# Attention stage: the schedule of the per-chunk PSUM products on TensorE and of their accumulation into ACC on VectorE, across the group steps

A Trainium2 kernel in raw Bass, reviewed for correctness before it was run.

## The reference

~~~python
import numpy as np
import jax
import jax.numpy as jnp
def _softmax(x, axis=-1):
    return jax.nn.softmax(x, axis=axis)
def _gelu(x):
    return jax.nn.gelu(x, approximate=True)
def _silu(x):
    return jax.nn.silu(x)
def _sigmoid(x):
    return jax.nn.sigmoid(x)
def _layernorm(x, axis=-1, eps=1e-05):
    m = jnp.mean(x, axis=axis, keepdims=True)
    v = jnp.var(x, axis=axis, keepdims=True)
    return (x - m) / jnp.sqrt(v + eps)
def _scatter_add(tgt, idx, src, axis=0):
    return tgt.at[idx].add(src)
def _segment_sum(src, seg, n):
    return jax.ops.segment_sum(src, seg, n)
kernel_name = 'mk_gnn_preln_d2_gnn_r16_206b36'
def setup_inputs(seed: int=0):
    np.random.seed(seed)
    _w = jnp.asarray
    def _rec_inputs():
        import jax
        import jax.numpy as jnp
        _gk = jax.random.key(seed)
        x = -0.0003713 + 1 * jax.random.normal(jax.random.fold_in(_gk, 1), (6250, 128), jnp.float32)
        src = jax.random.randint(jax.random.fold_in(_gk, 2), (200000,), 0, 6250, jnp.int32)
        dst = jnp.minimum((6250 * jax.random.uniform(jax.random.fold_in(_gk, 3), (200000,)) ** 2.0).astype(jnp.int32), 99999)
        _o = jnp.argsort(dst, stable=True)
        src = src[_o]
        dst = dst[_o]
        edge_attr_16 = 0.000196303 + 1.00016 * jax.random.normal(jax.random.fold_in(_gk, 11), (200000, 16), jnp.float32)
        return (x, src, dst, edge_attr_16)
    x, src, dst, edge_attr_16 = _rec_inputs()
    def _L0_gnn_setup():
        import jax, jax.numpy as jnp
        import numpy as np
        N_NODES = 6250
        LN_EPS = 1e-05
        def _mean_aggregate(h, src, dst):
            msgs = h[src]
            summed = jax.ops.segment_sum(msgs, dst, num_segments=N_NODES)
            cnt = jax.ops.segment_sum(jnp.ones_like(dst, dtype=h.dtype), dst, num_segments=N_NODES)
            return summed / jnp.maximum(cnt, 1.0)[:, None]
        def _sage_conv(h, src, dst, W_l, W_r, b):
            agg = _mean_aggregate(h, src, dst)
            return agg @ W_l.T + h @ W_r.T + b
        key = jax.random.key(seed)
        ks = jax.random.split(key, 10)
        d_in, d_hid, d_out = (128, 256, 128)
        n_edges = 100000
        x = jax.random.normal(ks[0], (N_NODES, d_in), dtype=jnp.float32)
        edge_index = jax.random.randint(ks[1], (2, n_edges), 0, N_NODES, dtype=jnp.int32)
        s1 = 1.0 / np.sqrt(d_in)
        s2 = 1.0 / np.sqrt(d_hid)
        return {'x': x, 'edge_index': edge_index, 'W1l': jax.random.uniform(ks[2], (d_hid, d_in), jnp.float32, -s1, s1), 'W1r': jax.random.uniform(ks[3], (d_hid, d_in), jnp.float32, -s1, s1), 'b1': jnp.zeros((d_hid,), jnp.float32), 'W2l': jax.random.uniform(ks[4], (d_out, d_hid), jnp.float32, -s2, s2), 'W2r': jax.random.uniform(ks[5], (d_out, d_hid), jnp.float32, -s2, s2), 'b2': jnp.zeros((d_out,), jnp.float32), 'gamma': jnp.ones((d_out,), jnp.float32), 'beta': jnp.zeros((d_out,), jnp.float32)}
    _L0_gnn_all = _L0_gnn_setup()
    _L0_gnn_in = {k: v for k, v in _L0_gnn_all.items() if k in ('W1l', 'W1r', 'b1', 'W2l', 'W2r', 'b2', 'gamma', 'beta')}
    del _L0_gnn_all
    def _L1_gnn_setup():
        import jax, jax.numpy as jnp
        import numpy as np
        NEG_SLOPE = 0.2
        def _gat_edge_forward(x, edge_index, edge_attr, W, W_edge, att_src, att_dst, att_edge, bias):
            N = x.shape[0]
            H, C = att_src.shape
            src, dst = (edge_index[0], edge_index[1])
            ones = jnp.ones((edge_attr.shape[0],), dtype=x.dtype)
            cnt = jax.ops.segment_sum(ones, dst, num_segments=N)
            attr_sum = jax.ops.segment_sum(edge_attr, dst, num_segments=N)
            loop_attr = attr_sum / jnp.maximum(cnt, 1.0)[:, None]
            loop_idx = jnp.arange(N, dtype=edge_index.dtype)
            src_all = jnp.concatenate([src, loop_idx])
            dst_all = jnp.concatenate([dst, loop_idx])
            attr_all = jnp.concatenate([edge_attr, loop_attr], axis=0)
            x_l = (x @ W).reshape(N, H, C)
            a_src = jnp.einsum('nhc,hc->nh', x_l, att_src)
            a_dst = jnp.einsum('nhc,hc->nh', x_l, att_dst)
            e = (attr_all @ W_edge).reshape(-1, H, C)
            a_edge = jnp.einsum('ehc,hc->eh', e, att_edge)
            logits = jax.nn.leaky_relu(a_src[src_all] + a_dst[dst_all] + a_edge, NEG_SLOPE)
            m = jax.ops.segment_max(logits, dst_all, num_segments=N)
            p = jnp.exp(logits - m[dst_all])
            denom = jax.ops.segment_sum(p, dst_all, num_segments=N)
            alpha = p / denom[dst_all]
            msgs = alpha[:, :, None] * x_l[src_all]
            out = jax.ops.segment_sum(msgs, dst_all, num_segments=N)
            return out.reshape(N, H * C) + bias
        key = jax.random.key(seed)
        ks = jax.random.split(key, 8)
        N, E, DIN, EDIM, H, C = (6250, 100000, 128, 16, 4, 32)
        s = 1.0 / np.sqrt(DIN)
        return {'x': jax.random.normal(ks[0], (N, DIN), jnp.float32), 'edge_index': jax.random.randint(ks[1], (2, E), 0, N, jnp.int64), 'edge_attr': jax.random.normal(ks[2], (E, EDIM), jnp.float32), 'W': jax.random.normal(ks[3], (DIN, H * C), jnp.float32) * s, 'W_edge': jax.random.normal(ks[4], (EDIM, H * C), jnp.float32) * (1.0 / np.sqrt(EDIM)), 'att_src': jax.random.normal(ks[5], (H, C), jnp.float32) * 0.1, 'att_dst': jax.random.normal(ks[6], (H, C), jnp.float32) * 0.1, 'att_edge': jax.random.normal(ks[7], (H, C), jnp.float32) * 0.1, 'bias': jnp.zeros((H * C,), jnp.float32)}
    _L1_gnn_all = _L1_gnn_setup()
    _L1_gnn_in = {k: v for k, v in _L1_gnn_all.items() if k in ('W', 'W_edge', 'att_src', 'att_dst', 'att_edge', 'bias')}
    del _L1_gnn_all
    return {'x': x, 'src': src, 'dst': dst, 'edge_attr_16': edge_attr_16, 'L0_gnn_W1l': _L0_gnn_in['W1l'], 'L0_gnn_W1r': _L0_gnn_in['W1r'], 'L0_gnn_b1': _L0_gnn_in['b1'], 'L0_gnn_W2l': _L0_gnn_in['W2l'], 'L0_gnn_W2r': _L0_gnn_in['W2r'], 'L0_gnn_b2': _L0_gnn_in['b2'], 'L0_gnn_gamma': _L0_gnn_in['gamma'], 'L0_gnn_beta': _L0_gnn_in['beta'], 'L1_gnn_W': _L1_gnn_in['W'], 'L1_gnn_W_edge': _L1_gnn_in['W_edge'], 'L1_gnn_att_src': _L1_gnn_in['att_src'], 'L1_gnn_att_dst': _L1_gnn_in['att_dst'], 'L1_gnn_att_edge': _L1_gnn_in['att_edge'], 'L1_gnn_bias': _L1_gnn_in['bias']}
def reference(x, src, dst, edge_attr_16, L0_gnn_W1l, L0_gnn_W1r, L0_gnn_b1, L0_gnn_W2l, L0_gnn_W2r, L0_gnn_b2, L0_gnn_gamma, L0_gnn_beta, L1_gnn_W, L1_gnn_W_edge, L1_gnn_att_src, L1_gnn_att_dst, L1_gnn_att_edge, L1_gnn_bias):
    import jax
    import jax.numpy as jnp
    def _L0_gnn_ref(x, edge_index, W1l, W1r, b1, W2l, W2r, b2, gamma, beta):
        import jax, jax.numpy as jnp
        import numpy as np
        N_NODES = 6250
        LN_EPS = 1e-05
        def _mean_aggregate(h, src, dst):
            msgs = h[src]
            summed = jax.ops.segment_sum(msgs, dst, num_segments=N_NODES)
            cnt = jax.ops.segment_sum(jnp.ones_like(dst, dtype=h.dtype), dst, num_segments=N_NODES)
            return summed / jnp.maximum(cnt, 1.0)[:, None]
        def _sage_conv(h, src, dst, W_l, W_r, b):
            agg = _mean_aggregate(h, src, dst)
            return agg @ W_l.T + h @ W_r.T + b
        src, dst = (edge_index[0], edge_index[1])
        h = jax.nn.relu(_sage_conv(x, src, dst, W1l, W1r, b1))
        h = _sage_conv(h, src, dst, W2l, W2r, b2)
        h = h + x
        mu = jnp.mean(h, axis=-1, keepdims=True)
        var = jnp.mean(jnp.square(h - mu), axis=-1, keepdims=True)
        return (h - mu) * jax.lax.rsqrt(var + LN_EPS) * gamma + beta
    def _L1_gnn_ref(x, edge_index, edge_attr, W, W_edge, att_src, att_dst, att_edge, bias):
        import jax, jax.numpy as jnp
        import numpy as np
        NEG_SLOPE = 0.2
        def _gat_edge_forward(x, edge_index, edge_attr, W, W_edge, att_src, att_dst, att_edge, bias):
            N = x.shape[0]
            H, C = att_src.shape
            src, dst = (edge_index[0], edge_index[1])
            ones = jnp.ones((edge_attr.shape[0],), dtype=x.dtype)
            cnt = jax.ops.segment_sum(ones, dst, num_segments=N)
            attr_sum = jax.ops.segment_sum(edge_attr, dst, num_segments=N)
            loop_attr = attr_sum / jnp.maximum(cnt, 1.0)[:, None]
            loop_idx = jnp.arange(N, dtype=edge_index.dtype)
            src_all = jnp.concatenate([src, loop_idx])
            dst_all = jnp.concatenate([dst, loop_idx])
            attr_all = jnp.concatenate([edge_attr, loop_attr], axis=0)
            x_l = (x @ W).reshape(N, H, C)
            a_src = jnp.einsum('nhc,hc->nh', x_l, att_src)
            a_dst = jnp.einsum('nhc,hc->nh', x_l, att_dst)
            e = (attr_all @ W_edge).reshape(-1, H, C)
            a_edge = jnp.einsum('ehc,hc->eh', e, att_edge)
            logits = jax.nn.leaky_relu(a_src[src_all] + a_dst[dst_all] + a_edge, NEG_SLOPE)
            m = jax.ops.segment_max(logits, dst_all, num_segments=N)
            p = jnp.exp(logits - m[dst_all])
            denom = jax.ops.segment_sum(p, dst_all, num_segments=N)
            alpha = p / denom[dst_all]
            msgs = alpha[:, :, None] * x_l[src_all]
            out = jax.ops.segment_sum(msgs, dst_all, num_segments=N)
            return out.reshape(N, H * C) + bias
        return _gat_edge_forward(x, edge_index, edge_attr, W, W_edge, att_src, att_dst, att_edge, bias)
    edge_index = jnp.stack([src, dst])
    h = jnp.maximum(_layernorm(x, axis=-1), 0.0)
    x = x + _L0_gnn_ref(h, edge_index, L0_gnn_W1l, L0_gnn_W1r, L0_gnn_b1, L0_gnn_W2l, L0_gnn_W2r, L0_gnn_b2, L0_gnn_gamma, L0_gnn_beta)
    h = jnp.maximum(_layernorm(x, axis=-1), 0.0)
    x = x + _L1_gnn_ref(h, edge_index, edge_attr_16, L1_gnn_W, L1_gnn_W_edge, L1_gnn_att_src, L1_gnn_att_dst, L1_gnn_att_edge, L1_gnn_bias)
    return x
_drawn_inputs = setup_inputs
def setup_inputs(seed=0):
    import zlib
    import numpy as np
    out = dict(_drawn_inputs(seed))
    spreads = {'L0_gnn_b1': (0.0, 0.1),
     'L0_gnn_b2': (0.0, 0.1),
     'L0_gnn_gamma': (1.0, 0.2),
     'L0_gnn_beta': (0.0, 0.1),
     'L1_gnn_bias': (0.0, 0.1)}
    factors = {'L1_gnn_att_dst': 14.77}
    for name, (base, spread) in spreads.items():
        noise = np.random.default_rng([zlib.crc32(name.encode()), seed]).standard_normal(out[name].shape)
        drawn = base * np.exp(spread * noise) if base else spread * noise
        out[name] = jnp.asarray(drawn.astype(out[name].dtype))
    for name, factor in factors.items():
        out[name] = (out[name] * factor).astype(out[name].dtype)
    return out
~~~

## The kernel before

This version passed the check below.

Parts that the change does not touch are left out, as marked.

~~~python
import itertools
from contextlib import ExitStack
import concourse.bass as bass
import numpy as np
from concourse import mybir
from concourse.alu_op_type import AluOpType as ALU
F32 = mybir.dt.float32
I32 = mybir.dt.int32
BF16 = mybir.dt.bfloat16
I16 = mybir.dt.int16
F32R = mybir.dt.float32r
ACT = mybir.ActivationFunctionType
AX = mybir.AxisListType
DVE_ONLY = (mybir.EngineType.DVE,)
P = 128
N_NODES, D = 6250, 128
N_EDGES, D_EDGE = 200000, 16
D_HID = 256
HEADS, C_HEAD = 4, 32
N_BLK = -(-N_NODES // P)
QUAD = 4
NB = -(-N_BLK // QUAD) * QUAD
TAIL = N_NODES - (N_BLK - 1) * P
J = 15
TRI = 3
NT = J // TRI
MAX_CHUNKS = (N_EDGES + N_BLK * (P - 1)) // P
N_GRP = 2 * -(-MAX_CHUNKS // (2 * J))
KC = -(-N_GRP * J // P)
NK = KC * P
assert NK >= (N_GRP + 1) * J
E_PAD = KC * P * P
SENTINEL = 16384
HW = C_HEAD + 1
XW = HEADS * HW
MW = XW + 2 * HEADS
BIG = float(2.0 ** 100)
EPS = 1e-5
SLOPE = 0.2
EP, ES = 125, 32
E_STEPS = N_EDGES // (EP * ES)
assert E_STEPS * EP * ES == N_EDGES
E_FIRST = 26
E_REST = E_STEPS - E_FIRST
NOV = -(-(N_EDGES // P) // P)
NSL = N_BLK + NOV
assert NSL % 2 == 0 and N_BLK % 7 == 0
NG = N_BLK // 7
NPR = -(-N_BLK // 2)
UN_S, UNITS = 16, P // 16
N_BF = 18
N_FR = N_BLK + N_BLK % 2 - N_BF
NV = N_BLK * P
C_BF, C_FR = 28, N_BLK - 28
C_CAST = [range(28, 35), range(35, 42), range(42, 49)]
C_AT = (1, 3, 5)
assert C_BF % 7 == 0 and C_FR == 7 * len(C_CAST)
PAST_ROW = 256.0
# ... lines 59 to 62 left out
class Chain:
    def __init__(self, eng, semaphore, i=None, per=0):
        self.eng, self.semaphore, self.i, self.per, self.n = eng, semaphore, i, per, 0
    def count(self):
        return self.n if self.i is None else self.i * self.per + self.n
    def mark(self, ins):
        ins.then_inc(self.semaphore, 1)
# ... lines 70 to 72 left out
    def link(self, ins, alone=False):
        self.mark(ins)
        if alone:
            hold(self.eng, self.semaphore, self.count())
        else:
            self.join()
    def end(self):
# ... lines 80 to 94 left out
def build(nc, x, src, dst, edge_attr, W1l, W1r, b1, W2l, W2r, b2, gamma, beta,
          W, W_edge, att_src, att_dst, att_edge, bias, out):
    with ExitStack() as top:
        stages = []
        used, stale, kinds = [], [], {}
        def sb(name, shape, dt=F32, at=top):
            return at.enter_context(nc.sbuf_tensor(f"{name}_{len(stages)}", shape, dt))
        def ps(name, shape, at):
            return at.enter_context(nc.psum_tensor(f"{name}_{len(stages)}", shape, F32))
        def sem(name, at, gathers=False):
            for n in itertools.count():
                h = at.enter_context(nc.semaphore(f"{name}_{len(stages)}" + n * "_"))
# ... lines 107 to 110 left out
        s_pq = top.enter_context(nc.semaphore("p_q"))
        kinds[s_pq.num] = True
        s_src = [top.enter_context(nc.semaphore(f"row_g{u}")) for u in range(4)]
        for h in s_src:
            kinds[h.num] = True
        src_pad = nc.dram_tensor("src_pad", [E_PAD], I32).ap()
        dst_pad = nc.dram_tensor("dst_pad", [E_PAD], I32).ap()
        ae_tab = nc.dram_tensor("ae_tab", [N_EDGES * HEADS + 4 * P * HEADS], F32).ap()
        s_tab = nc.dram_tensor("s_tab", [NOV * P + NV, 4], F32).ap()
        r_tab = nc.dram_tensor("r_tab", [NOV * P + P, D], F32).ap()
        ae_t = nc.dram_tensor("ae_t", [P, HEADS, NK], F32).ap()
        rel_tab = nc.dram_tensor("rel_tab", [NK, P], BF16).ap()
        blk_tab = nc.dram_tensor("blk_tab", [1, NK], I16).ap()
        a_tab = nc.dram_tensor("a_tab", [NSL, P, N_BLK * P], BF16).ap()
        x_keep = nc.dram_tensor("x_keep", [P, NB, D], F32).ap()
        x_tab = nc.dram_tensor("x_tab", [NV, XW], F32).ap()
        RCNT = sb("RCNT", [P, NB])
        NOEDGE = sb("NOEDGE", [P, NB])
        ADST = sb("ADST", [P, NB, HEADS])
        SELF = sb("SELF", [P, NB, HEADS])
        tables_at = nc.sbuf_base
        SRC = sb("SRC", [P, NK], I16)
        REL = sb("REL", [P, NK], BF16)
        KEY = sb("KEY", [P, NK])
        LAST = sb("LAST", [P, NK], BF16)
        LINK = sb("LINK", [1, NK], BF16)
        WHOLE = sb("WHOLE", [1, NK], BF16)
        OHB = sb("OHB", [P, NK], BF16)
# ... lines 139 to 144 left out
        AE = sb("AE", [P, HEADS, NK])
        XS = ExitStack()
        ones = sb("ones", [P, P], F32, XS)
        SUMS = sb("SUMS", [P, NB, D], F32, XS)
        WT = sb("WT", [P, 3 * QUAD * D], F32, XS)
        W1T = WT[:, 0:2 * D_HID].rearrange("p (a b) -> p a b", a=2)
        W2T = WT[:, 2 * D_HID:2 * D_HID + 4 * D].rearrange("p (m l o) -> p m l o", m=2, l=2)
        WX = sb("WX", [P, XW + HEADS], F32, XS)
        BD = sb("BD", [P, 8, HEADS], F32, XS)
# ... lines 154 to 157 left out
        H = sb("H", [P, NB, XW], F32, XS)
        lastp = sb("lastp", [P, 1], F32, XS)
        MB = sb("MB", [P, HEADS, D_EDGE], F32, XS)
        OVG_I = sb("OVG_I", [P, N_BLK], I32, XS)
        DFREE = sb("DFREE", [P, NOV, P], I16, XS)
        DCOL = sb("DCOL", [P, NOV], F32, XS)
        START = sb("START", [P, N_BLK + 1], F32, XS)
        flat_a = AE[:].rearrange("p h k -> p (h k)")
        flat_c = SUMS[:].rearrange("p b f -> p (b f)")
        CS = ExitStack()
        identb = sb("identb", [P, P], BF16, CS)
        EKI = sb("EKI", [P, NPR + NOV], I32, CS)
        LEN = sb("LEN", [P, NPR + NOV], F32, CS)
        SECOND = sb("SECOND", [P, NPR], F32, CS)
        VAL = sb("VAL", [P, N_BLK, 4], F32, CS)
        OVI = sb("OVI", [P, N_BLK], I32, CS)
        SPL = sb("SPL", [P, C_BF, 3, D], BF16, CS)
        CPR = sb("CPR", [P, C_FR, 2, D], F32R, CS)
# ... lines 176 to 191 left out
        def front(at, block):
# ... lines 193 to 233 left out
            X = flat_c[:, 0:NB * D].rearrange("p (b f) -> p b f", b=NB)
            zr = sb("zr", [P, 4 * P], F32, at)
            BROW = flat_a[:, 0:NV].bitcast(I32).rearrange("p (b e) -> p b e", e=P)
            ae_o = flat_a[:, NV:NV + 3 * P].rearrange("p (u e) -> p u e", u=3)
            pieces = SPL[:].rearrange("p b s f -> p (b s f)")
            OHA = pieces[:, 0:KC * P].rearrange("p (c n) -> p c n", c=KC)
            OHB_ = pieces[:, KC * P:KC * (P + N_BLK)].rearrange("p (c n) -> p c n", c=KC)
# ... lines 241 to 255 left out
            HIST = sb("HIST", [P, N_BLK], F32, at)
            S1 = sb("S1", [P, P], F32, at)
            S2 = sb("S2", [P, P], F32, at)
            EV = sb("EV", [P, P], F32, at)
            OD = sb("OD", [P, P], F32, at)
# ... lines 261 to 265 left out
            NXT = sb("NXT", [P, N_BLK], F32, at)
# ... lines 267 to 274 left out
            BC = sb("BC", [P, 7, P], BF16, at)
# ... lines 276 to 280 left out
            TOT = sb("TOT", [P, N_BLK], F32, at)
            INC = sb("INC", [P, N_BLK], F32, at)
# ... lines 283 to 310 left out
            AHEAD = 22
# ... lines 312 to 374 left out
            def _(act):
# ... lines 376 to 410 left out
                def second(k):
                    act.wait_ge(s_rs, k + 1)
                    q = slice(7 * k, 7 * k + 7)
                    if 7 * k < C_BF:
                        act.copy(SPL[:, q, 1], X[:, q]).then_inc(s_h2, 1)
                    else:
                        act.copy(CPR[:, 7 * k - C_BF:7 * k - C_BF + 7, 0], X[:, q]).then_inc(s_h2, 1)
                more(8)
# ... lines 419 to 423 left out
                for k in range(NG):
# ... lines 425 to 427 left out
                    if 7 * k < C_BF:
                        last.then_inc(s_h1, 1)
                        act.wait_ge(s_h1, 2 * k + 1)
                        act.copy(SPL[:, q, 0], H[:, q, 0:D]).then_inc(s_h1, 1)
                    else:
                        last.then_inc(s_h1, 2)
                    more(2)
# ... lines 435 to 499 left out
            def _(dve):
# ... lines 501 to 561 left out
                def residual(k):
                    q = slice(7 * k, 7 * k + 7)
                    dve.wait_ge(s_h1, 2 * k + 2)
                    if 7 * k < C_BF:
                        dve.tensor_tensor(X[:, q], H[:, q, 0:D], SPL[:, q, 0], ALU.subtract).then_inc(s_rs, 1)
                    else:
                        dve.tensor_scalar(X[:, q].bitcast(I32), H[:, q, 0:D].bitcast(I32), 12, 12,
                                          ALU.arith_shift_right, ALU.logical_shift_left).then_inc(s_rs, 1)
                def lowest(k):
                    q = slice(7 * k, 7 * k + 7)
                    if 7 * k < C_BF:
                        dve.wait_ge(s_h2, k + 1)
                        dve.tensor_tensor(SPL[:, q, 2], X[:, q], SPL[:, q, 1], ALU.subtract)
                    else:
                        dve.wait_ge(s_rs, k + 1)
                        dve.tensor_tensor(CPR[:, 7 * k - C_BF:7 * k - C_BF + 7, 1], H[:, q, 0:D], X[:, q], ALU.subtract)
# ... lines 578 to 607 left out
                NX = psx[:, 192:192 + N_BLK]
# ... lines 609 to 661 left out
        def count_sums(at, block):
# ... lines 663 to 694 left out
            KB = sb("KB", [P, 2, 2 * P], BF16, at)
            ODD = N_BLK + N_BLK % 2
            RING = 3
            col_h = ioh[:].rearrange("p a b -> p (a b)")
            LH = sb("LH", [P, 2, 2, P, 2], BF16, at)
            iol = sb("iol", [P, P], BF16, at)
            OHL = sb("OHL", [P, RING, 2 * UN_S, P], BF16, at)
            ohh_at = tables_at + C_FR * P * 4
            assert ohh_at % 32 == 0 and ohh_at + RING * 2 * UN_S * ODD * 2 <= tables_end
            OHH = nc.alloc_sbuf_tensor_at("OHH_c", [P, RING, 2 * UN_S * ODD], BF16, offset=ohh_at)
            R = sb("R", [P, 2, D], F32, at)
            RP = sb("RP", [P, 2, D], F32, at)
            SAME = sb("SAME", [P, 2, 2, P], F32, at)
            OVG = sb("OVG", [P, 2, QUAD, D], F32, at)
            TT = OVG[0:NOV, 0].rearrange("t b f -> t (b f)")
            SCN = OVG[0:NOV, 1]
            LM = sb("LM", [NOV, 4], F32, at)
            LT = sb("LT", [4, NOV], F32, at)
            CX = sb("CX", [4, NOV], F32, at)
            CR = sb("CR", [NOV, 4], F32, at)
# ... lines 715 to 718 left out
            psT = at.enter_context(nc.psum_tensor("psT", [P, 1024], BF16))
            A = [flat_tile(0), flat_tile(1)]
            assert tables_at + C_FR * P * 4 <= tables_end
            AR = nc.alloc_sbuf_tensor_at("AR_c", [P, C_FR, P], F32R, offset=tables_at)
# ... lines 723 to 734 left out
            for i, t in enumerate(order):
                if t >= N_BLK or t % 2 == 0:
                    fetched.append(t // 2 if t < N_BLK else NPR + t - N_BLK)
                    first.append(i)
                    last.append(i)
                last[-1] = i
                of.append(len(fetched) - 1)
            NQ = NB // QUAD
            BEHIND = place[NSL - 1] + 7
# ... lines 744 to 747 left out
            def _(sp):
                for i, t in enumerate(order):
                    sp.wait_ge(s_ev, UNITS * (i + 1))
                    sp.dma_start(a_tab[t].rearrange("p (h s) -> p h s", h=N_BLK), A[i % 2]).then_inc(s_sv[i % 2], 16)
                    o = order[i - 3] - N_BLK if i >= 3 else -1
                    if o >= 0:
                        sp.wait_ge(s_rp, o + 1)
# ... lines 755 to 840 left out
            def _(pe):
# ... lines 842 to 848 left out
                def counts(i, u):
# ... lines 850 to 852 left out
                    if n >= 2:
                        pe.wait_ge(s_ev, n - 1)
                    w, step = (2 * N_BLK, 2 * N_BLK) if order[i] < N_BLK else (N_BLK, ODD)
                    many = UN_S * N_BLK // w
                    for c in range(many):
# ... lines 858 to 922 left out
            def _(dve):
                c = Chain(dve, own)
                def keys(f):
# ... lines 926 to 933 left out
                    if t < NPR:
                        dve.scalar_tensor_tensor(KB[:, f % 2, P:], rowi[:], SECOND[:, t:t + 1], hi_i[:],
                                                 ALU.is_ge, ALU.add).then_inc(s_kb, 1)
                    else:
                        dve.tensor_copy(KB[:, f % 2, P:], hi_i[:]).then_inc(s_kb, 1)
                    dve.wait_ge(s_kb, f + 1)
                def one_hots(i, u):
# ... lines 941 to 946 left out
                    pairs = order[i] < N_BLK
                    k, w = (UN_S, 2 * N_BLK) if pairs else (2 * UN_S, ODD)
                    apart = 2 if pairs else 1
                    q = LH[:, f % 2, :, UN_S * u + order[i] % apart:UN_S * (u + 2):apart]
                    def one_hot(out, key, columns, w):
# ... lines 952 to 957 left out
                def rows(i):
                    t = order[i]
                    if t < N_BLK:
                        to = SUMS[:, t, 0:D]
                    else:
                        o = t - N_BLK
                        to = R[:, o % 2]
# ... lines 965 to 1046 left out
        FS_ = ExitStack()
        SPB = sb("SPB", [P, N_BF, 3, D], BF16, FS_)
        SPR = sb("SPR", [P, N_FR, 2, D], F32R, FS_)
        def hidden(at, block):
            PAIR = 2
            NP2 = -(-N_BLK // PAIR)
            HU = 4
# ... lines 1054 to 1066 left out
            TT = sb("TT", [P, 2, 2 * PAIR * D], F32, at)
            HID = sb("HID", [P, 2, 2, PAIR * P], F32, at)
# ... lines 1069 to 1224 left out
        ADDED = 10
        def product_and_norm(at, block):
            NQ = NB // QUAD
            WA = XW + HEADS
# ... lines 1229 to 1278 left out
            A = [flat_tile(0), flat_tile(1)]
            HALF = (N_BLK + 1) // 2
# ... lines 1281 to 1288 left out
            GE = sb("GE", [N_BLK, P], F32, at)
            BK = sb("BK", [P, P], F32, at)
# ... lines 1291 to 1293 left out
            RELR = rows3[:, 0].bitcast(BF16)[:, 0:P]
# ... lines 1295 to 1298 left out
            AR = sb("AR", [P, 3, 8, P], F32R, at)
            KL = sb("KL", [1, 2, P + 1], F32, at)
            psg = ps("psg", [P, 512], at)
            R = sb("R", [P, 2, D], F32, at)
            RP = sb("RP", [P, 2, D], F32, at)
            SAME = sb("SAME", [P, 2, 2, P], F32, at)
            OVG = sb("OVG", [P, 2, QUAD, D], F32, at)
            X = WT[:].rearrange("p (t b f) -> p t b f", t=3, b=QUAD)
# ... lines 1307 to 1312 left out
            U = sb("U", [P, QUAD, D], F32, at)
            V = sb("V", [P, QUAD, D], F32, at)
            HT = sb("HT", [P, QUAD * P], F32, at)
            room = sb("room", [P, 4, P * HEADS], F32, at)
            aer, AEP = room[:, 0:2], room[:, 2:4]
            LENT = NB - 15
# ... lines 1319 to 1346 left out
            LAST_I = NSL - 1
# ... lines 1348 to 1376 left out
            def _(pool):
                def beta(q):
                    n = 1 if q < NQ - 1 else 1
                    pool.wait_ge(s_xl[q % 3], 16 * (q // 3 + n))
                    pool.tensor_tensor(X[:, q % 3], X[:, q % 3], bet[:, None, :].to_broadcast([P, QUAD, D]), ALU.add
                                       ).then_inc(s_b, 1)
                flat = ae_tab.rearrange("(o e) -> o e", o=1)
                def edge_terms(n):
# ... lines 1385 to 1389 left out
                    known = (E_FIRST + steps_for[n]) * EP * ES * HEADS
                    rows_ = flat if steps_for[n] == E_REST else flat[:, 0:known]
                    pool.indirect_dma_start(aer[:, n % 2, :], None, rows_, bass.IndirectOffsetOnAxis(
                        ap=ek4i[:, n:n + 1], axis=1)).then_inc(s_ag[n % 2], 16)
# ... lines 1394 to 1427 left out
            def _(act):
                def load(q):
                    if q >= 3:
                        act.wait_ge(s_xk[q % 3], 16 * (q // 3))
                    if q < NQ - 1:
                        act.dma_start(X[:, q % 3], xb[:, QUAD * q:QUAD * q + QUAD, :]).then_inc(s_xl[q % 3], 16)
                    else:
                        act.dma_start(X[0:TAIL, q % 3, 0], x[full * P:, :]).then_inc(s_xl[q % 3], 16)
                def sqrt(n):
# ... lines 1437 to 1460 left out
                def keep(q):
                    if q < NQ - 1:
                        act.wait_ge(s_bi, q + 1)
                    else:
                        act.wait_ge(s_bl, 1)
                    if q < ADDED:
                        act.dma_start(kept[:, QUAD * q:QUAD * q + QUAD, :], X[:, q % 3]).then_inc(s_xk[q % 3], 16)
                    else:
                        act.dma_start(x_keep[:, QUAD * q:QUAD * q + QUAD, :], X[:, q % 3]).then_inc(s_xk[q % 3], 16)
                def store(q):
# ... lines 1471 to 1643 left out
            def _(dve):
                c = Chain(dve, own)
                def rows(i):
                    t = order[i]
                    if t < N_BLK:
                        to = SUMS[:, t, 0:D]
                    else:
                        o = t - N_BLK
                        to = R[:, o % 2]
# ... lines 1653 to 1847 left out
        ACC = sb("ACC", [P, NB, MW])
        def attention(at, block):
            R = J * HEADS
            UN = 12
# ... lines 1852 to 1891 left out
            SCR = sb("SCR", [R, 4, P], F32, at)
            ADT = sb("ADT", [NB, 3, HEADS, P], BF16, at)
            ADG = sb("ADG", [P, J, 3, HEADS], BF16, at)
            LP = sb("LP", [P, HEADS, J], F32, at)
            mine = sb("mine", [P, 2], F32, at)
            own = sem("a_own", at)
            BLK = sb("BLK", [1, N_GRP + 2, 16], I16, at)
            idx = sb("idx", [P, 4, J], I32, at)
            G = sb("G", [P, 4, J, XW], F32, at)
            OH = sb("OH", [P, 4, J, P], F32, at)
            OHT = sb("OHT", [P, 3, J, P], BF16, at)
            MSG = sb("MSG", [P, 2, J, MW], F32, at)
            KB = sb("KB", [P, HEADS, J], F32, at)
            L = sb("L", [P, HEADS, J], F32, at)
            DL = sb("DL", [P, HEADS, J], F32, at)
            KT = sb("KT", [R, P], F32, at)
            MS = sb("MS", [R, P + 1], F32, at)
            FS, LS, FW, CM = (SCR[:, n] for n in range(4))
# ... lines 1910 to 1925 left out
            PR = pq[:, P:P + R].rearrange("p (h j) -> p h j", h=HEADS)
# ... lines 1927 to 1934 left out
            END = MAX_CHUNKS - (N_GRP - 1) * J
# ... lines 1936 to 1962 left out
            def _(pool):
                def step(i, u, g, left):
                    pool.wait_ge(s_i, g + 1)
                    hold(pool, s_ms, g + 1)
                    for j in range(END if left == 0 else J):
                        pool.indirect_dma_start(
                            G[:, u % 4, j, :], None, x_tab, bass.IndirectOffsetOnAxis(
# ... lines 1970 to 1973 left out
            def _(act):
# ... lines 1975 to 2002 left out
                act.wait_ge(s_ael, 16)
                def step(i, u, g, left):
                    weights = act.copy(ws[:], WHOLE[:, bass.ds(g * J, J)])
                    if left is not None and left < 3:
                        weights.then_inc(s_i, 1)
                    if left != 0:
                        one_hot_rows(g + 1, i, u + 1)
                    act.wait_ge(s_l, g + 1)
                    if left is None or left >= 3:
                        act.copy(idx[:, (u + 3) % 4, :], SRC[:, bass.ds((g + 3) * J, J)]).then_inc(s_i, 1)
                    if left != 0:
                        keys(g + 1)
                        turned(g + 1)
                    else:
                        act.wait_ge(s_m, (g + 1) * NT)
                    act.wait_ge(s_fx, g + 1)
# ... lines 2019 to 2026 left out
            def _(pe):
                def block_terms(g):
                    for q in range(3 * HEADS):
                        mm = pe.matmul(pg[:, q * J:(q + 1) * J], ADT[:, q // HEADS, q % HEADS, :],
                                       OHB[0:NB, bass.ds(g * J, J)], start=True, stop=True)
                    mm.then_inc(s_tr, 1)
                def turn_keys(g):
                    hold(pe, s_kb, g + 1)
                    pe.transpose(pk, KB[:].rearrange("p h j -> p (h j)"), ident[:]).then_inc(s_tk, 1)
                def spread(g, u, chunks):
                    if chunks[0] == 0:
                        pe.wait_ge(s_l, g + 1)
                        pe.wait_ge(s_ag, g + 1)
                        pe.wait_ge(s_ot, g + 1)
                    for j in chunks:
                        mm = pe.matmul(px[:, j * 3 * HEADS:(j + 1) * 3 * HEADS], OHT[:, u % 3, j, :],
                                       ADG[:, j].rearrange("p s h -> p (s h)"), start=True, stop=True)
                    if chunks[-1] == J - 1:
                        mm.then_inc(s_x, 1)
                def sums(g, u, banks):
                    for t in banks:
                        pe.wait_ge(s_c, (g + 2) * J + (t + 1) * TRI)
                        for j in range(TRI * t, TRI * t + TRI):
                            k = (NT * (u + 2) + t) % 3, (j % TRI) * MW
                            mm = pe.matmul(pu[:, k[0], k[1]:k[1] + MW], OH[:, u % 4, j, :], MSG[:, u % 2, j, :],
                                           start=True, stop=True)
                        mm.then_inc(s_m, 1)
                pe.sem_inc(s_x, 3)
                for h in range(HEADS):
                    mm = pe.transpose(pt[0:NB, 0, h * P:h * P + P], ADST[:, :, h], ident[:])
                mm.then_inc(s_at, 1)
                pe.wait_ge(s_ac, 2)
                pe.wait_ge(s_ad, 2)
                block_terms(0)
                turn_keys(0)
                spread(0, 0, range(J))
                sums(-2, -2, range(4))
                def step(i, u, g, left):
                    hold(pe, s_l, g + 2)
                    pe.transpose(pl, L[:].rearrange("p h j -> p (h j)"), ident[:]).then_inc(s_lt, 1)
                    sums(g - 2, u - 2, (4,))
                    if left != 0:
                        block_terms(g + 1)
                    hold(pe, s_cm, g + 1)
                    pe.matmul(pc[0:1, 0:R], CM[:, 0:1], ident[0:R, 0:R], start=True, stop=True)
                    pe.matmul(pc[0:1, R:2 * R], CM[:, P - 1:P], ident[0:R, 0:R],
                              start=True, stop=True).then_inc(s_row, 1)
                    if left != 0:
                        pe.wait_ge(s_kc, g + 1)
                        turn_keys(g + 1)
                    pe.wait_ge(s_mp, g + 1)
                    pe.wait_ge(s_ms, g + 4)
                    sums(g - 1, u - 1, (0, 1, 2))
                    pe.wait_ge(s_cc, g + 1)
                    pe.matmul(pc[0:R, 128:129], cin[:].rearrange("o h j -> o (h j)"), ident[0:1, 0:1],
                              start=True, stop=True)
                    pe.matmul(pc[0:R, 129:130], cbk[:].rearrange("o h j -> o (h j)"), ident[0:1, 0:1],
                              start=True, stop=True).then_inc(s_col, 1)
                    if left != 0:
                        spread(g + 1, u + 1, range(4))
                    hold(pe, s_r, g + 1)
                    pe.transpose(pc[:, 192:192 + R], CM, ident[0:R, 0:R]).then_inc(s_rt, 1)
                    if left != 0:
                        spread(g + 1, u + 1, range(4, J - 1))
                    pe.wait_ge(s_fm, g + 1)
                    pe.matmul(pf, OH[0:1, u % 4, 0, :], f1[:], start=True, stop=True).then_inc(s_fx, 1)
                    if left != 0:
                        spread(g + 1, u + 1, (J - 1,))
                    sums(g - 1, u - 1, (3,))
                steps(pe, step)
                sums(N_GRP - 2, UN - 2, (4,))
                pe.wait_ge(s_ms, N_GRP + 4)
                pe.wait_ge(s_mp, N_GRP + 1)
                sums(N_GRP - 1, UN - 1, range(END // TRI))
            @block.vector
            def _(dve):
                def one_hot(g, u):
                    dve.tensor_tensor(OH[:, u % 4], rowq[:, None, :].to_broadcast([P, J, P]),
                                      REL[:, bass.ds(g * J, J)][:, :, None].to_broadcast([P, J, P]),
                                      ALU.is_equal).then_inc(s_o, 1)
                def messages(g, u, n=J):
                    dve.wait_ge(s_p, g + 2)
                    dve.tensor_tensor(MSG[:, u % 2, 0:n, 0:XW].rearrange(x_l, h=HEADS)[:, :, :, 0:C_HEAD],
                                      G[:, u % 4, 0:n].rearrange(x_l, h=HEADS)[:, :, :, 0:C_HEAD],
                                      jh(PR)[:, 0:n, :, None].to_broadcast([P, n, HEADS, C_HEAD]),
                                      ALU.mult).then_inc(s_ms, 1)
                def masks(g):
                    dve.wait_ge(s_kc, g + 1)
                    dve.tensor_tensor(MS[:, 1:P], KT[:, 0:P - 1], KT[:, 1:P], ALU.subtract)
                    dve.tensor_scalar(FS, KT[:], KT[:, 0:1], -1.0, ALU.subtract, ALU.mult)
                    dve.tensor_scalar(LS, KT[:], KT[:, P - 1:P], None, ALU.subtract).then_inc(s_mk, 1)
                def blocks(g, at_, to=None):
                    _, v = nc.values_load_multi_w_load_instructions(
                        BLK[0:1, bass.ds(g + 2, 1), at_:at_ + 8], engines=DVE_ONLY, min_val=0, max_val=NB - 1,
                        skip_runtime_bounds_check_because="a block's number counts blocks begun so far, less one")
                    if to is None:
                        blk[at_:at_ + 8] = v
                    else:
                        to[at_:at_ + 8] = v
                def sums(g, u, chunks):
                    for j in chunks:
                        if j % TRI == 0:
                            dve.wait_ge(s_m, (g + 2) * NT + j // TRI + 1)
# ... lines 2130 to 2142 left out
                dve.tensor_scalar(mine[:, 0:1], coli[:], -4.0, None, ALU.mult).then_inc(s_mi, 1)
                dve.memset(pf, 0.0)
                dve.tensor_copy(rowq, rowi[:]).then_inc(s_zero, 1)
                dve.wait_ge(s_ac, 1)
                flat_t = SCR[0:NB].rearrange("b h p -> b (h p)")
                dve.tensor_tensor(flat_t, pt[0:NB, 0, :], ADT[:, 0].rearrange("b h p -> b (h p)"), ALU.subtract
                                  ).then_inc(s_ad, 1)
                dve.wait_ge(s_zero, 1)
                one_hot(0, 0)
                dve.wait_ge(s_ac, 2)
                dve.tensor_tensor(ADT[:, 2], SCR[0:NB], ADT[:, 1], ALU.subtract).then_inc(s_ad, 1)
                one_hot(1, 1)
                dve.memset(MS[:], -BIG)
                dve.memset(last_m[:], -BIG)
                dve.memset(aa[:], -BIG)
                dve.memset(ab[:], -BIG)
                dve.memset(wb[:], -BIG)
                dve.memset(PR, 0.0)
                dve.memset(OH[:, 2:4].bitcast(BF16), 0.0)
                dve.memset(MSG[:].bitcast(BF16), 0.0)
                dve.memset(G[:, 3].bitcast(BF16), 0.0)
                dve.memset(ACC[:].bitcast(BF16), 0.0).then_inc(s_zero, 1)
                dve.wait_ge(s_zero, 2)
                for signal, n in ((s_c, 3 * TRI), (s_fx, 1), (s_p, 1), (s_mp, 1)):
                    dve.sem_inc(signal, n)
                masks(0)
                dve.wait_ge(s_ael, 16)
                dve.wait_ge(s_bl, 16)
                blk = [None] * 16
                n_own = 10
                end = [None] * 16
                blocks(N_GRP - 2, 8, end)
                blocks(N_GRP - 1, 0, end)
                blocks(-2, 0)
                sums(-2, -2, range(8))
                flat = "o h j -> o (h j)"
                x_l = "p j (h c) -> p j h c"
                def step(i, u, g, left):
                    c = Chain(dve, own, i, UN * n_own)
                    c.n = u * n_own
                    before = (g - 1, u - 1)
                    def row(t, at_, n, k=HEADS):
                        return t[:, bass.ds(g * J + at_, n)][:, None, :].to_broadcast([1, k, n])
                    messages(g - 1, u - 1)
                    dve.wait_ge(s_x, g + 4)
                    c.mark(dve.tensor_reduce(LP[:], px_l, AX.X, ALU.add))
                    blocks(g - 2, 8)
                    c.join()
                    c.mark(dve.tensor_tensor(LP[:], LP[:], AE[:, :, bass.ds(g * J, J)], ALU.add))
                    sums(g - 2, u - 2, (8,))
                    if left == 0:
                        dve.wait_ge(s_g[u % 4], 16 * J * ((UN // 4) * i + u // 4) + 16 * END)
                    else:
                        dve.wait_ge(s_g[u % 4], 16 * J * ((UN // 4) * i + u // 4 + 1))
                    a_src = G[:, u % 4, :, C_HEAD:XW:HW].rearrange("p j h -> p h j")
                    c.join()
                    c.mark(dve.tensor_tensor(L[:], a_src, LP[:], ALU.add))
                    sums(g - 2, u - 2, (9,))
                    c.join()
                    dve.scalar_tensor_tensor(L[:], L[:], SLOPE, L[:], ALU.mult, ALU.max).then_inc(s_l, 1)
                    sums(g - 2, u - 2, (10,))
                    dve.wait_ge(s_lt, g + 1)
                    c.mark(dve.tensor_tensor_scan(FW, MS[:, 0:P], pl, -BIG, ALU.add, ALU.max))
                    sums(g - 2, u - 2, (11,))
                    c.join()
                    dve.tensor_tensor_scan(CM[:, ::-1], MS[:, P:0:-1], FW[:, ::-1], -BIG,
                                           ALU.add, ALU.max).then_inc(s_cm, 1)
                    sums(g - 2, u - 2, (12,))
                    if left is None or left >= 2:
                        one_hot(g + 2, u + 2)
                    blocks(g - 1, 0)
                    sums(g - 2, u - 2, (13,))
                    dve.tensor_tensor(aa[:, :, 1:], row(WHOLE, 0, J - 1), row(LINK, 1, J - 1), ALU.add)
                    dve.tensor_tensor(ab[:, :, 0:J - 1], row(WHOLE, 1, J - 1), row(LINK, 1, J - 1), ALU.add)
                    dve.tensor_tensor(wa[:, :, 0:1], last_m[:, :, None], row(LINK, 0, 1), ALU.add)
                    sums(g - 2, u - 2, (14,))
                    dve.wait_ge(s_row, g + 1)
                    c.link(dve.tensor_copy(rows[:].rearrange("o a h j -> o (a h j)"), pc[0:1, 0:2 * R]))
                    scale(c, g - 1)
                    dve.tensor_tensor(wa[:, :, 1:], rows[:, 1, :, 0:J - 1], row(LINK, 1, J - 1), ALU.add)
                    c.link(dve.tensor_tensor(wb[:, :, 0:J - 1], rows[:, 0, :, 1:], row(LINK, 1, J - 1), ALU.add))
                    dve.tensor_tensor_scan(cin[:].rearrange(flat), aa[:].rearrange(flat), wa[:].rearrange(flat),
                                           -BIG, ALU.add, ALU.max)
                    dve.tensor_tensor_scan(cbk[:].rearrange(flat)[:, ::-1], ab[:].rearrange(flat)[:, ::-1],
                                           wb[:].rearrange(flat)[:, ::-1], -BIG, ALU.add, ALU.max).then_inc(s_cc, 1)
                    sums(*before, (0,))
                    dve.wait_ge(s_i, g + 4)
                    dve.wait_ge(s_cc, g + 1)
                    dve.scalar_tensor_tensor(last_m[:], cin[:, :, J - 1], ws[:, J - 1:J],
                                             rows[:, 1, :, J - 1], ALU.add, ALU.max)
                    c.link(dve.scalar_tensor_tensor(f0[:], cbk[:, :, 0], ws[:, 0:1],
                                                    rows[:, 0, :, 0], ALU.add, ALU.max))
                    c.link(dve.tensor_tensor(f0[:], f0[:], cin[:, :, 0], ALU.max))
                    dve.tensor_tensor(f0[:], cin[:, :, 0], f0[:], ALU.subtract).then_inc(s_fd, 1)
                    dve.wait_ge(s_col, g + 1)
                    c.mark(dve.scalar_tensor_tensor(CM, FS, pc[0:R, 128:129], CM, ALU.add, ALU.max))
                    sums(*before, (1,))
                    c.join()
                    dve.scalar_tensor_tensor(CM, LS, pc[0:R, 129:130], CM, ALU.add, ALU.max).then_inc(s_r, 1)
                    sums(*before, (2, 3))
                    dve.wait_ge(s_f, g + 1)
                    dve.tensor_scalar(f1[:], f1[:], -1.0, None, ALU.add).then_inc(s_fm, 1)
                    sums(*before, (4,))
                    dve.wait_ge(s_rt, g + 1)
                    dve.wait_ge(s_mp, g + 1)
                    dve.tensor_tensor(DL[:], L[:], pm, ALU.subtract).then_inc(s_dl, 1)
                    sums(*before, (5,))
                    dve.tensor_tensor(MSG[:, u % 2, :, XW:XW + HEADS], jh(pm),
                                      LAST[:, bass.ds(g * J, J)][:, :, None].to_broadcast([P, J, HEADS]), ALU.mult)
                    sums(*before, (6,))
                    if left != 0:
                        masks(g + 1)
                    sums(*before, (7,))
                    assert c.n == (u + 1) * n_own, (c.n, n_own)
                steps(dve, step)
                c = Chain(dve, own, N_GRP // UN, UN * n_own)
                messages(N_GRP - 1, UN - 1, END)
                blk[:] = end
                sums(N_GRP - 2, UN - 2, range(8, J))
                scale(c, N_GRP - 1)
                c.join()
                sums(N_GRP - 1, UN - 1, range(END))
        stage(attention)
        def finish(at, block):
            NQ = NB // QUAD
            s_d = sem("f_d", at)
            s_m = sem("f_m", at)
            s_e = sem("f_e", at)
            s_o = sem("f_o", at)
            s_ab = sem("f_ab", at)
            s_s = sem("f_s", at)
            s_t = sem("f_t", at)
            s_x = [sem(f"f_x{k}", at) for k in range(NQ)]
            shape = [P, NB, HEADS]
            sl = sb("sl", shape, F32, at)
            mr = sb("mr", shape, F32, at)
            mx = sb("mx", shape, F32, at)
            de = sb("de", [P, 2, NB, HEADS], F32, at)
            ex = sb("ex", [P, 2, NB, HEADS], F32, at)
            A = sb("A", [P, NB, D], F32, at)
            B = sb("B", [P, 3, QUAD, D], F32, at)
            X = sb("X", [P, NB - QUAD * ADDED, D], F32, at)
            H = sb("H", [P, NB, XW], F32, at)
            full = N_BLK - 1
            o = out[0:full * P].rearrange("(b p) f -> p b f", p=P)
            Hh = H[:].rearrange("p b (h c) -> p b h c", h=HEADS)
            Ah = ACC[:, :, 0:XW].rearrange("p b (h c) -> p b h c", h=HEADS)
# ... lines 2290 to 2307 left out
            def _(dve):
# ... lines 2309 to 2331 left out
                def weigh(q):
# ... lines 2333 to 2335 left out
                    dve.tensor_tensor(heads(a), Ah[:, blocks(q), :, 0:C_HEAD], by(0, q), ALU.mult)
                    dve.wait_ge(s_x[q], 16 if q < ADDED else 32)
                    dve.tensor_tensor(heads(b), Hh[:, blocks(q), :, 0:C_HEAD], by(1, q), ALU.mult).then_inc(s_ab, 1)
                def add(q):
# ... lines 2340 to 2369 left out
_INS = ["x", "src", "dst", "edge_attr_16", "L0_gnn_W1l", "L0_gnn_W1r", "L0_gnn_b1", "L0_gnn_W2l", "L0_gnn_W2r",
        "L0_gnn_b2", "L0_gnn_gamma", "L0_gnn_beta", "L1_gnn_W", "L1_gnn_W_edge", "L1_gnn_att_src",
        "L1_gnn_att_dst", "L1_gnn_att_edge", "L1_gnn_bias"]
def kernel(**inputs):
# ... lines 2374 to 2377 left out
    for name in _INS:
        a = np.ascontiguousarray(inputs[name])
        arrays["in_" + name] = a
        args.append(nc.dram_tensor("in_" + name, a.shape, mybir.dt.from_np(a.dtype), kind="ExternalInput").ap())
    result = nc.dram_tensor("out", (N_NODES, D), F32, kind="ExternalOutput").ap()
# ... lines 2383 to 2386 left out
~~~

## The change

The change moves the first part of each group's segment sums out of the latency-bound middle of a step. TensorE now issues banks 0 to 2 of the previous group at the end of a step and banks 3 and 4 at the start of the next. VectorE adds chunks 0 to 8 in one run just after the logits' partial sums, where it used to spread chunks 0 to 7 between the links of the segment-max chain. The last step keeps the old interleaving, so the epilogue after the loop stays as it was.

~~~diff
--- before.py
+++ after.py
@@ -2059,13 +2059,13 @@
                 pe.wait_ge(s_ad, 2)
                 block_terms(0)
                 turn_keys(0)
                 spread(0, 0, range(J))
-                sums(-2, -2, range(4))
+                sums(-2, -2, range(3))
                 def step(i, u, g, left):
+                    sums(g - 2, u - 2, (3, 4))
                     hold(pe, s_l, g + 2)
                     pe.transpose(pl, L[:].rearrange("p h j -> p (h j)"), ident[:]).then_inc(s_lt, 1)
-                    sums(g - 2, u - 2, (4,))
                     if left != 0:
                         block_terms(g + 1)
                     hold(pe, s_cm, g + 1)
                     pe.matmul(pc[0:1, 0:R], CM[:, 0:1], ident[0:R, 0:R], start=True, stop=True)
@@ -2075,9 +2075,10 @@
                         pe.wait_ge(s_kc, g + 1)
                         turn_keys(g + 1)
                     pe.wait_ge(s_mp, g + 1)
                     pe.wait_ge(s_ms, g + 4)
-                    sums(g - 1, u - 1, (0, 1, 2))
+                    if left == 0:
+                        sums(g - 1, u - 1, (0, 1, 2))
                     pe.wait_ge(s_cc, g + 1)
                     pe.matmul(pc[0:R, 128:129], cin[:].rearrange("o h j -> o (h j)"), ident[0:1, 0:1],
                               start=True, stop=True)
                     pe.matmul(pc[0:R, 129:130], cbk[:].rearrange("o h j -> o (h j)"), ident[0:1, 0:1],
@@ -2091,9 +2092,9 @@
                     pe.wait_ge(s_fm, g + 1)
                     pe.matmul(pf, OH[0:1, u % 4, 0, :], f1[:], start=True, stop=True).then_inc(s_fx, 1)
                     if left != 0:
                         spread(g + 1, u + 1, (J - 1,))
-                    sums(g - 1, u - 1, (3,))
+                    sums(g - 1, u - 1, (3,) if left == 0 else (0, 1, 2))
                 steps(pe, step)
                 sums(N_GRP - 2, UN - 2, (4,))
                 pe.wait_ge(s_ms, N_GRP + 4)
                 pe.wait_ge(s_mp, N_GRP + 1)
@@ -2173,24 +2174,25 @@
                 end = [None] * 16
                 blocks(N_GRP - 2, 8, end)
                 blocks(N_GRP - 1, 0, end)
                 blocks(-2, 0)
-                sums(-2, -2, range(8))
                 flat = "o h j -> o (h j)"
                 x_l = "p j (h c) -> p j h c"
                 def step(i, u, g, left):
                     c = Chain(dve, own, i, UN * n_own)
                     c.n = u * n_own
-                    before = (g - 1, u - 1)
+                    def last_sums(*chunks):
+                        if left == 0:
+                            sums(g - 1, u - 1, chunks)
                     def row(t, at_, n, k=HEADS):
                         return t[:, bass.ds(g * J + at_, n)][:, None, :].to_broadcast([1, k, n])
                     messages(g - 1, u - 1)
                     dve.wait_ge(s_x, g + 4)
                     c.mark(dve.tensor_reduce(LP[:], px_l, AX.X, ALU.add))
                     blocks(g - 2, 8)
                     c.join()
                     c.mark(dve.tensor_tensor(LP[:], LP[:], AE[:, :, bass.ds(g * J, J)], ALU.add))
-                    sums(g - 2, u - 2, (8,))
+                    sums(g - 2, u - 2, range(9))
                     if left == 0:
                         dve.wait_ge(s_g[u % 4], 16 * J * ((UN // 4) * i + u // 4) + 16 * END)
                     else:
                         dve.wait_ge(s_g[u % 4], 16 * J * ((UN // 4) * i + u // 4 + 1))
@@ -2224,9 +2226,9 @@
                     dve.tensor_tensor_scan(cin[:].rearrange(flat), aa[:].rearrange(flat), wa[:].rearrange(flat),
                                            -BIG, ALU.add, ALU.max)
                     dve.tensor_tensor_scan(cbk[:].rearrange(flat)[:, ::-1], ab[:].rearrange(flat)[:, ::-1],
                                            wb[:].rearrange(flat)[:, ::-1], -BIG, ALU.add, ALU.max).then_inc(s_cc, 1)
-                    sums(*before, (0,))
+                    last_sums(0)
                     dve.wait_ge(s_i, g + 4)
                     dve.wait_ge(s_cc, g + 1)
                     dve.scalar_tensor_tensor(last_m[:], cin[:, :, J - 1], ws[:, J - 1:J],
                                              rows[:, 1, :, J - 1], ALU.add, ALU.max)
@@ -2235,25 +2237,25 @@
                     c.link(dve.tensor_tensor(f0[:], f0[:], cin[:, :, 0], ALU.max))
                     dve.tensor_tensor(f0[:], cin[:, :, 0], f0[:], ALU.subtract).then_inc(s_fd, 1)
                     dve.wait_ge(s_col, g + 1)
                     c.mark(dve.scalar_tensor_tensor(CM, FS, pc[0:R, 128:129], CM, ALU.add, ALU.max))
-                    sums(*before, (1,))
+                    last_sums(1)
                     c.join()
                     dve.scalar_tensor_tensor(CM, LS, pc[0:R, 129:130], CM, ALU.add, ALU.max).then_inc(s_r, 1)
-                    sums(*before, (2, 3))
+                    last_sums(2, 3)
                     dve.wait_ge(s_f, g + 1)
                     dve.tensor_scalar(f1[:], f1[:], -1.0, None, ALU.add).then_inc(s_fm, 1)
-                    sums(*before, (4,))
+                    last_sums(4)
                     dve.wait_ge(s_rt, g + 1)
                     dve.wait_ge(s_mp, g + 1)
                     dve.tensor_tensor(DL[:], L[:], pm, ALU.subtract).then_inc(s_dl, 1)
-                    sums(*before, (5,))
+                    last_sums(5)
                     dve.tensor_tensor(MSG[:, u % 2, :, XW:XW + HEADS], jh(pm),
                                       LAST[:, bass.ds(g * J, J)][:, :, None].to_broadcast([P, J, HEADS]), ALU.mult)
-                    sums(*before, (6,))
+                    last_sums(6)
                     if left != 0:
                         masks(g + 1)
-                    sums(*before, (7,))
+                    last_sums(7)
                     assert c.n == (u + 1) * n_own, (c.n, n_own)
                 steps(dve, step)
                 c = Chain(dve, own, N_GRP // UN, UN * n_own)
                 messages(N_GRP - 1, UN - 1, END)
~~~

## The check

The check is the build for the chip, then a run in the instruction-level simulator with its race detector on. The run must end, and the outputs must be finite and agree with the reference within bounds. The ways it can end:

A. it passes
B. a data race: two accesses to the same memory (SBUF, PSUM or DRAM) that nothing orders, a PSUM bank conflict among them
C. a semaphore race: a wait that different increments can meet, or an increment or clear that is not ordered with a wait and can change what the wait sees
D. deadlock or hang: instructions wait on each other for ever, whether the build finds the cycle, the simulator stops, or the run times out
E. NaN or inf turns up in an output or on the way
F. wrong values: finite, but they differ from the reference by more than the check allows
G. a read of memory that was never written or still holds another tile's data, or an access out of bounds
H. the build refuses the kernel: no space, an operand or instruction that the hardware rules do not allow, or a check of the builder such as low-precision accumulation
I. the chip stops the program with an error

## The review, before the run

Sizes: `MAX_CHUNKS` = 1611, `N_GRP` = 108, `UN` = 12, `NT` = 5 and `END` = 1611 − 107·15 = 6. `steps` is not shown. However, `left is None`, `bass.ds(g * J, J)`, `Chain(dve, own, i, ...)` and an unroll of 12 = lcm(4, 3, 2) all point to a run-time loop over `i`. Its body is traced once, and a peeled last trip has a numeric `left`.

**PSUM ring `pu`.** Number the banks n = (g+2)·5 + t.
- TensorE waits for `s_c` ≥ 3n+3. `s_c` starts at 9, so bank n−3 must be fully consumed, and that is the bank reused.
- The TensorE order is still monotone: (−2: 0,1,2), then (3,4), then the next group's 0,1,2. The last step does (0,1,2), then (3), then (4) after the loop.
- 60 % 3 = 0, so the bank phase matches across trips.
- Every matmul has `start=True` and nothing accumulates in PSUM, so the has-written bits do no harm.

**Deadlock.**
- At the top of step g, VectorE's `range(9)` needs banks 0 to 2 of g−2, which TensorE issued at the end of step g−1.
- TensorE's banks 3 and 4 need chunks 0–2 and 3–5, which VectorE consumes before it waits for bank 3 at chunk 9. Both banks precede `hold(pe, s_l, g + 2)`, so there is no cycle.
- Banks 0 to 2 of g−1 need chunks 8, 11 and 14 of g−2, all consumed before `s_cc`.
- In the last step `last_sums(0)` finds its bank issued before TensorE waits for `s_cc`. The tail balances.

**MSG and OH reuse.** `one_hot(g + 2, u + 2)` follows chunk 12 of g−2, which waits for bank 4, the last reader of that OH slot. The LAST columns of `MSG[:, u % 2]` are written after chunk 14. `messages(g-1)` overwrites the slot of g−3, whose banks were all awaited one step earlier. TensorE's banks 3 and 4 still precede `turn_keys(g+1)`, so order passed on through the key transposes is kept.

**Order on ACC.** `scale(c, g - 1)` still comes after chunk 14 of g−2 and before every sum of g−1. Back-to-back sums already occurred in the old prologue and epilogue. `n_own` is unaffected, since `sums` takes no chain.

**Block numbers in `blk`: least trust.** `blk` is a Python list of run-time values, filled when `blocks` is traced.
- Before, every value used in a step was loaded in that step: `blocks(g - 2, 8)` ahead of chunks 8–14, and `blocks(g - 1, 0)` ahead of chunks 0–7 of g−1.
- Now `sums(g - 2, u - 2, range(9))` runs before this step's `blocks(g - 1, 0)`, so chunks 0–7 use values loaded one step earlier.
- For u = 1 to 11 those are the previous unrolled step's values, which is right.
- For u = 0 the body is traced while `blk[0:8]` holds the values of `blocks(-2, 0)`, loaded once before the loop. The load at u = 11 only rebinds the list during tracing. It does not feed the back edge.

In trip 0 the u = 0 values are correct. In each later looped trip, chunks 0–7 of group 12i−2 go to the block numbers of row 0 of `BLK`, the dummy group's, presumably block 0. With eight looped trips these are groups 10, 22, 34, 46, 58, 70 and 82.

`dst` follows 6250·u², so block 0 owns about √(128/6250) = 14 % of the edges, roughly 224 chunks. Group 10 (chunks 150–157) may therefore be right by luck. The other six groups send about 48 chunks, some 6100 edges, to the wrong block. Block 0 gains foreign messages, weights and maxima, and later blocks lose theirs.

The indices stay in range and the accesses stay ordered, so the race detector has nothing to report. Denominators keep their self term, so the result should be finite but wrong.

What could rescue it is a register assignment in which the u = 11 load lands on the pre-loop registers. No line arranges that, and `end`, also loaded before the loop, relies on such values surviving it. Eight more live registers are a small build risk.

Chances: A 13%, B 3%, C 1%, D 3%, E 2%, F 73%, G 1%, H 3%, I 1%.

Forecast: F

## The result

The version gave wrong values.

~~~text
output 0 (6250, 128): relative error 6.093e-02 (under 2e-2 is asked for); farthest at (3781, 125): 0.2901144027709961 for -2.7262778282165527
~~~

## The repair

A later version passed the same check. Against the failing version:

~~~diff
--- before.py
+++ after.py
@@ -2183,18 +2183,20 @@
                     def last_sums(*chunks):
                         if left == 0:
                             sums(g - 1, u - 1, chunks)
                     def row(t, at_, n, k=HEADS):
                         return t[:, bass.ds(g * J + at_, n)][:, None, :].to_broadcast([1, k, n])
                     messages(g - 1, u - 1)
                     dve.wait_ge(s_x, g + 4)
                     c.mark(dve.tensor_reduce(LP[:], px_l, AX.X, ALU.add))
                     blocks(g - 2, 8)
+                    if u == 0:
+                        blocks(g - 2, 0)
                     c.join()
                     c.mark(dve.tensor_tensor(LP[:], LP[:], AE[:, :, bass.ds(g * J, J)], ALU.add))
                     sums(g - 2, u - 2, range(9))
                     if left == 0:
                         dve.wait_ge(s_g[u % 4], 16 * J * ((UN // 4) * i + u // 4) + 16 * END)
                     else:
                         dve.wait_ge(s_g[u % 4], 16 * J * ((UN // 4) * i + u // 4 + 1))
                     a_src = G[:, u % 4, :, C_HEAD:XW:HW].rearrange("p j h -> p h j")
                     c.join()
~~~

## Why

The fault is in how the block numbers reach VectorE's `sums`. `blk` is a Python list whose entries are run-time values. `blk[at_:at_ + 8] = v` rebinds entries while the body is traced, and each `sums` keeps whichever values the list held at that moment.

The moved line `sums(g - 2, u - 2, range(9))` needs `blk[0:8]` for group g−2. Until `blk[:] = end` after the loop, the only loads into that half are `blocks(-2, 0)` before the loop and `blocks(g - 1, 0)` in each step, which comes after the moved line. A step's chunks 0 to 7 therefore use the values the list held before that step's own load was traced.

For u = 1 to 11 those values come from the previous unrolled step of the same trip, which loaded group (g−1)−1 = g−2. They are right.

For u = 0 the list still holds the result of `blocks(-2, 0)` when the body is traced. That load reads row 0 of `BLK` once, before the loop. The load at u = 11 rebinds the list later in tracing and cannot change instructions already emitted for u = 0.

In trip 0 group g−2 is −2, so row 0 is correct. In looped trip i ≥ 1 the u = 0 step adds chunks 0 to 7 of group 12i−2 under row 0's block numbers. `N_GRP` is 108 and `UN` is 12. If `steps` peels the last of nine trips, these are groups 10, 22, 34, 46, 58, 70 and 82.

The failing element fits this. Node 3781 lies in block 29 (29·128 + 69). With `dst` following 6250·u², about √(3781/6250) = 0.778 of the 200000 edges come before it, which is chunk 1215 without padding. If each block begins a new chunk, padding for 29 earlier blocks averages half a chunk each and gives about 1230. Group 82 begins at chunk 82·15 = 1230.

Block 29 holds about 2640 edges, some 21 chunks. Losing up to eight of them can change a row's softmax sum greatly, yet leave it finite. Six or seven such groups among 108 do not contradict the reported 6.093e-02, though no total was worked out.

In the version before, chunks 0 to 7 of group g−1 were summed in the step that had just run `blocks(g - 1, 0)`, so nothing in `blk[0:8]` crossed the loop's back edge.

The repair adds two lines:

`if u == 0:`
`blocks(g - 2, 0)`

They stand before the moved `sums`. At u = 0 the right row is now loaded inside the trip, and later values of u keep the previous step's load. This cures the cause: every block number that the loop body's `sums` use is loaded in the same trip. That version passed the same check. The addition is confined to u = 0, and TensorE's new order, `last_sums` and the trimmed prologue stay as they were, so those parts did not cause the failure.

Some things are not settled. The body of `steps` and the lines of `sums` that use `blk` are left out. The contents of `BLK` row 0, presumably block 0, are not shown. Nor is it shown which blocks received the misplaced sums, or whether the peeled trip's u = 0 step was also wrong.

## On a chip

Yes, the same wrong sums would be expected on a chip, because the emitted instructions use block numbers loaded before the loop, whatever executes them. This rests on the code and the simulator's values; a chip run is not shown.

## The review in hindsight

The review was right in both letter and cause. The deciding step was asking when each entry of `blk` is loaded relative to the `sums` that uses it, and treating u = 0 apart from the other unrolled steps: "The load at u = 11 only rebinds the list during tracing. It does not feed the back edge."

It listed group 82 among the misplaced groups. The reported farthest node lies near the start of that group by the chunk arithmetic.

It depended on `steps` being a run-time loop traced once, which it inferred from `left is None`, `bass.ds` and the unroll of 12. The repair's `if u == 0:` supports that inference. The claim that the foreign sums land in block 0 was marked as presumed and remains unconfirmed.

## What to carry to other kernels

When work moves across a step boundary in a loop that is traced once and run many times, list every Python-held run-time value the moved code uses and find the load that precedes it in the traced body. At the first unrolled step, a value with no earlier load in the traced body comes from before the loop on every trip, even though the last unrolled step rebinds the same Python name. Either reload it at the top of the trip or keep the load and the use in one step. Balanced semaphore counts say nothing about this, since every access can be ordered and in range while the index is stale.
